# A change to a kernel

A Trainium2 kernel in Tile. Each change is traced through the code before it is run; then its result is given, and at the end why.

## The inputs

From the reference program:

~~~python
kernel_name = 'mk_conv_preact_d2_conv_nchw96_69f851'
~~~

The reference program's inputs, by name, type and shape:

~~~text
x: float32 [32, 96, 56, 56]
L0_conv_w1: float32 [576, 96, 1, 1]
L0_conv_b1: float32 [576]
L0_conv_g1: float32 [576]
L0_conv_be1: float32 [576]
L0_conv_m1: float32 [576]
L0_conv_v1: float32 [576]
L0_conv_w2: float32 [576, 1, 3, 3]
L0_conv_b2: float32 [576]
L0_conv_g2: float32 [576]
L0_conv_be2: float32 [576]
L0_conv_m2: float32 [576]
L0_conv_v2: float32 [576]
L0_conv_w3: float32 [96, 576, 1, 1]
L0_conv_b3: float32 [96]
L0_conv_g3: float32 [96]
L0_conv_be3: float32 [96]
L0_conv_m3: float32 [96]
L0_conv_v3: float32 [96]
L1_conv_conv0_w: float32 [32, 32, 3, 3]
L1_conv_conv0_b: float32 [32]
L1_conv_conv05_w: float32 [64, 64, 1, 1]
L1_conv_conv05_b: float32 [64]
L1_conv_conv1_w: float32 [64, 64, 1, 1]
L1_conv_conv1_b: float32 [64]
L1_conv_conv2_w: float32 [96, 96, 3, 3]
L1_conv_conv2_b: float32 [96]
L1_conv_alpha_w1: float32 [8, 32]
L1_conv_alpha_b1: float32 [8]
L1_conv_alpha_w2: float32 [1, 8]
L1_conv_alpha_b2: float32 [1]
L1_conv_gfreq_w1: float32 [8, 32]
L1_conv_gfreq_b1: float32 [8]
L1_conv_gfreq_w2: float32 [128, 8]
L1_conv_gfreq_b2: float32 [128]
L1_conv_gsp_w1: float32 [8, 32]
L1_conv_gsp_b1: float32 [8]
L1_conv_gsp_w2: float32 [64, 8]
L1_conv_gsp_b2: float32 [64]
L1_conv_gfft_w1: float32 [8, 32]
L1_conv_gfft_b1: float32 [8]
L1_conv_gfft_w2: float32 [128, 8]
L1_conv_gfft_b2: float32 [128]
~~~

## The kernel

This version passes the check below. Parts that the changes do not touch are left out, as marked.

~~~python
import math
from contextlib import ExitStack
import concourse.bass as bass
import concourse.tile as tile
from concourse import bass_isa, mybir
from concourse._compat import with_exitstack
from concourse.masks import make_identity
F32 = mybir.dt.float32
F32R = mybir.dt.float32r
BF16 = mybir.dt.bfloat16
FP8 = mybir.dt.float8e4
U8 = mybir.dt.uint8
U32 = mybir.dt.uint32
AF = mybir.ActivationFunctionType
ALU = mybir.AluOpType
AX = mybir.AxisListType
PSUM = bass.MemoryType.PSUM
C, H, W = 96, 56, 56
HW = H * W
HID = 576
NB = 5
NQ = HID // 32
HH, HN = H // 2, 14 * W // 2
PQ = 30
QS = (HH + 1) * PQ + 2
NCH = 7
CR = H // NCH
CN = CR * W
G = 32
L = 57
MAGIC = 1.5 * 2.0**23
TWO_PI = 6.283185
BN_EPS = 1e-5
SLACK = 0.3
GO_F, GI_FR, GI_FI = 0, 64, 192
GO_S, GI_S = 320, 352
GO_T, GI_TR, GI_TI = 480, 544, 672
NG = 800
def blk(b):
    return 128 if b < NB - 1 else HID - 128 * (NB - 1)
def view(ap, offset, dims):
    return bass.AP(ap.tensor, ap.offset + offset, [list(ap.ap[0])] + [list(d) for d in dims])
class Step:
    def __init__(self, run, key=None, after=(), psum=None, until=None, **work):
        self.run, self.key, self.after, self.work = run, key, dict(after), work
        self.psum, self.until = psum, until
def arrange(streams, loose, buffers, lead, B):
    free = {"pe": 0.0}
    done = {}
    held = {k: [0.0] * n for k, n in buffers.items()}
    total = [sum(sum(x.work.values()) for x in q) for q in streams]
    at, spent = [0] * len(streams), [0.0] * len(streams)
    asleep = {}
    awake = []
    def ready(x):
        return max([done[k] + lag for k, lag in x.after.items()], default=0.0)
    def stages(x):
        t = ready(x)
        if x.psum:
            t = max(t, held[x.psum][0])
        for eng, w in x.work.items():
            t = max(t, free.get(eng, 0.0))
            yield eng, t, t + w
            t += w
    def settle(x):
        lacking = [k for k in x.after if k not in done]
        if lacking:
            asleep.setdefault(lacking[0], []).append(x)
        else:
            awake.append(x)
    def issue(x):
        end = ready(x)
        for eng, t, end in list(stages(x)):
            free[eng] = end
            if x.psum and eng == x.until:
                held[x.psum] = held[x.psum][1:] + [end]
        x.run()
        if x.key is not None:
            done[x.key] = end
            for y in asleep.pop(x.key, []):
                settle(y)
    for x in loose:
        settle(x)
    while awake or any(at[n] < len(q) for n, q in enumerate(streams)):
        due = [x for x in awake if ready(x) <= free["pe"]]
        options = []
        for n, q in enumerate(streams):
            if at[n] < len(q) and all(k in done for k in q[at[n]].after):
                starts = [t for _, t, _ in stages(q[at[n]])] or [0.0]
                slack = SLACK if "pe" in q[at[n]].work else 10 * SLACK
                options.append((max(starts[0] - free["pe"] - slack, 0.0), spent[n] / total[n] + lead[n] / B, n))
        if due or not options:
            x = min(due or awake, key=ready)
            awake.remove(x)
            issue(x)
            continue
        _, _, n = min(options)
        x = streams[n][at[n]]
        at[n] += 1
        spent[n] += sum(x.work.values())
        issue(x)
@with_exitstack
def block_kernel(ctx: ExitStack, tc: tile.TileContext, out: bass.AP, a: dict):
    nc = tc.nc
    x_in = a["x"]
    B = x_in.shape[0]
    cp = ctx.enter_context(tc.tile_pool(name="const", bufs=1))
    xp = ctx.enter_context(tc.tile_pool(name="xp", bufs=3))
    p2 = ctx.enter_context(tc.tile_pool(name="p2", bufs=2))
    ps0 = ctx.enter_context(tc.tile_pool(name="ps0", bufs=2, space=PSUM))
    ps1 = ctx.enter_context(tc.tile_pool(name="ps1", bufs=4, space=PSUM))
    dp = ctx.enter_context(tc.tile_pool(name="dram", bufs=2, space=bass.MemoryType.DRAM))
    def bank(pool, name):
        return pool.tile([128, 512], F32, tag="bank", name=name)
    def pair(name):
        return ps0.tile([128, 2, 512], F32, tag="pair", name=name)
    groups = ((0, 2 * G), (G, G), (2 * G, 0))
    xts = {}
    def load(i):
        xt = xp.tile([C, HW], F32, tag="x", name=f"x{i}")
        for p, c in groups:
            nc.sync.dma_start(out=xt[p : p + G, :], in_=x_in[i, c : c + G].rearrange("c h w -> c (h w)"))
        xts[i] = xt
    load(0)
    def const(name, eng=nc.scalar):
        src = a[name]
        t = cp.tile(list(src.shape), F32, tag=name, name=name)
        eng.dma_start(out=t, in_=src)
        return t
    gmat = const("gmat")
    with tc.tile_pool(name="prep", bufs=1) as pp:
        def load_tmp(name):
            src = a[name]
            t = pp.tile(list(src.shape), F32, tag=name, name=name)
            nc.scalar.dma_start(out=t, in_=src)
            return t
        def quantise(w, p, name, dst=None):
            nc.scalar.activation(w, w, AF.Tanh)
            mx = pp.tile([p, 1], F32, tag=f"mx{name}", name=f"mx{name}")
            nc.vector.tensor_reduce(mx, w, AX.X, ALU.max, apply_absolute_value=True)
            am = pp.tile([p, 1], F32, tag=f"am{name}", name=f"am{name}")
            nc.gpsimd.partition_all_reduce(am, mx, p, bass_isa.ReduceOp.max)
            rc = pp.tile([p, 1], F32, tag=f"rc{name}", name=f"rc{name}")
            nc.vector.tensor_scalar(am, am, 2.0, None, ALU.mult)
            nc.vector.reciprocal(rc, am)
# ... lines 146 to 148 left out
            nc.vector.tensor_scalar(w, w, 15.0, None, ALU.subtract)
            if dst is not None:
                nc.vector.tensor_copy(dst, w, saturate=False)
        w1 = cp.tile([C, 128 * NB], F32R, tag="w1r", name="w1r")
        nc.vector.memset(w1[:, HID:].bitcast(F32), 0.0)
# ... lines 154 to 157 left out
        w3 = cp.tile([128, NB * C], FP8, tag="w3q", name="w3q")
# ... lines 159 to 161 left out
        for g in range(NQ):
            d = cp.tile([128, 4, 128], FP8, tag=f"dw{g}", name=f"dw{g}")
            nc.vector.tensor_tensor(
# ... lines 165 to 167 left out
                ALU.mult,
                saturate=False,
            )
            dw.append(d)
        v5 = load_tmp("vec576")
        v4 = load_tmp("vec32")
        v3 = load_tmp("vec96")
        def batchnorm(v, p, at, n, name):
            col = lambda k: v[:, at + k * n : at + (k + 1) * n]
            s = cp.tile([p, n], F32, tag=f"s{name}", name=f"s{name}")
            o = cp.tile([p, n], F32, tag=f"o{name}", name=f"o{name}")
            nc.vector.tensor_scalar(s, col(4), BN_EPS, None, ALU.add)
            nc.scalar.activation(s, s, AF.Sqrt)
            nc.vector.reciprocal(s, s)
            nc.vector.tensor_tensor(s, s, col(1), ALU.mult)
            nc.vector.tensor_tensor(o, col(0), col(3), ALU.subtract)
            nc.vector.tensor_tensor(o, o, s, ALU.mult)
            nc.vector.tensor_tensor(o, o, col(2), ALU.add)
            return s, o
        A1, B1 = batchnorm(v5, 128, 0, NB, "1")
        nc.vector.tensor_scalar(A1, A1, 16.0, None, ALU.mult)
        nc.vector.tensor_scalar(B1, B1, 16.0 * 15.0, 7.5, ALU.mult, ALU.add)
        A2, B2 = batchnorm(v4, 128, 0, NQ, "2")
        nc.vector.tensor_scalar(A2, A2, 16.0 * 512.0 / 15.0, None, ALU.mult)
        nc.vector.tensor_scalar(B2, B2, 16.0 * 15.0, 7.5, ALU.mult, ALU.add)
        A3, B3 = batchnorm(v3, C, 0, 1, "3")
        nc.vector.tensor_scalar(A3, A3, 512.0 / 225.0, None, ALU.mult)
        def signed(name, factor):
            w = const(name)
            f = load_tmp(factor)
            nc.vector.tensor_tensor(w, w, f, ALU.mult)
            return w
        raw = load_tmp("wc")
        wc = cp.tile([C, 6, 3 * C], F32, tag="wcw", name="wcw")
        tap = lambda k: raw[:, 3 * C * k : 3 * C * (k + 1)]
        sm = pp.tile([C, 3 * C], F32, tag="wsum", name="wsum")
        nc.vector.tensor_scalar(wc[:, 0, :], tap(0), 1.0 / 4, None, ALU.mult)
        nc.gpsimd.tensor_copy(wc[:, 5, :], tap(2))
        nc.vector.tensor_tensor(sm, tap(0), tap(2), ALU.add)
        for k, op in ((1, ALU.add), (2, ALU.subtract)):
            nc.vector.tensor_tensor(wc[:, k, :], sm, tap(1), op)
            nc.vector.tensor_scalar(wc[:, k, :], wc[:, k, :], -1.0 / 6, None, ALU.mult)
        nc.vector.scalar_tensor_tensor(sm, tap(2), 4.0, tap(0), ALU.mult, ALU.add)
        for k, f in ((3, 2.0), (4, -2.0)):
            nc.vector.scalar_tensor_tensor(wc[:, k, :], tap(1), f, sm, ALU.mult, ALU.add)
            nc.vector.tensor_scalar(wc[:, k, :], wc[:, k, :], 1.0 / 24, None, ALU.mult)
        cw1 = signed("cw1", "coef1")
        bias1 = signed("bias1", "bcoef1")
        cw2 = signed("cw2", "coef2")
    p1 = ctx.enter_context(tc.tile_pool(name="p1", bufs=1))
    p3 = ctx.enter_context(tc.tile_pool(name="p3", bufs=3))
    ident32 = const("ident32")
    e57t, e2t, e2 = const("e57t"), const("e2t"), const("e2")
    ee = const("ee")
    hil2 = const("hil2")
    freq, turn = const("freq"), const("turn")
    pat, bias2 = const("pat"), const("bias2")
    mw1, mb1, mw2 = const("mw1"), const("mb1"), const("mw2")
    mwa, mba = const("mwa"), const("mba")
    w0, b0 = const("w0p"), const("b0")
    bc = const("bc")
    mhalf = cp.tile([C, 1], F32, tag="mhalf", name="mhalf")
    nc.vector.memset(mhalf, -0.5)
    q1s = []
    for k in range(2):
        t = cp.tile([128, 4, QS], FP8, tag=f"q1s{k}", name=f"q1s{k}")
        nc.gpsimd.memset(t, 0.0)
        q1s.append(t)
    q2 = []
    for b in range(NB):
        t = cp.tile([128, 4, 2 * HN], FP8, tag=f"q2_{b}", name=f"q2_{b}")
        if b == NB - 1:
            nc.gpsimd.memset(t, 0.0)
        q2.append(t)
    s0 = cp.tile([128, QS], F32, tag="s0", name="s0")
    nc.gpsimd.memset(s0, 0.0)
    cat = cp.tile([C, H + 2, W + 2], F32, tag="cat", name="cat")
    nc.gpsimd.memset(cat, 0.0)
    def group_stats(s, stats, name):
        def first():
            mv = p2.tile([C, 2], F32, tag="mv", name=f"mv{name}")
            st = p2.tile([C, 4], F32, tag="st", name=f"st{name}")
            mean, rstd, gap, d = (st[:, k : k + 1] for k in range(4))
            s["mean"], s["rstd"], s["gap"], s["dev"] = mean, rstd, gap, d
            nc.vector.bn_aggr(mv, stats().rearrange("p c s -> p (c s)"))
            pm = bank(ps1, f"pm{name}")
            nc.tensor.matmul(pm[:C, 0:1], gmat, mv[:, 0:1], start=True, stop=True)
            nc.vector.tensor_copy(mean, pm[:C, 0:1])
            nc.vector.tensor_tensor(d, mv[:, 0:1], mean, ALU.subtract)
            s["t"] = p2.tile([C, 1], F32, tag="gt", name=f"gt{name}")
            nc.vector.scalar_tensor_tensor(s["t"], d, d, mv[:, 1:2], ALU.mult, ALU.add)
        def second():
            pv = bank(ps1, f"pv{name}")
            nc.tensor.matmul(pv[:C, 0:1], gmat, s["t"], start=True, stop=True)
            ve = p2.tile([C, 1], F32, tag="ve", name=f"ve{name}")
            nc.vector.tensor_scalar(ve, pv[:C, 0:1], 1e-5, None, ALU.add)
            nc.gpsimd.tensor_tensor(s["rstd"], ve, mhalf, ALU.pow)
            nc.vector.tensor_tensor(s["gap"], s["dev"], s["rstd"], ALU.mult)
        return first, second
    def quant_act(ps, scale, offset, dst, whole):
        nc.scalar.activation(dst, ps, AF.Relu, bias=offset, scale=scale)
        w = whole.bitcast(U32)
        nc.vector.tensor_scalar(w, w, 4, 0x0F0F0F0F, ALU.logical_shift_right, ALU.bitwise_and)
    stats2 = {}
    loose = []
    def layer0(i):
        s = {"d": {}}
        def parity(u, half=None):
            if half is None:
                return view(xts[i], W * (u // 2) + u % 2, [[2 * W, HH], [2, HH]])
            return view(xts[i], W * (u // 2) + u % 2 + 2 * W * 14 * half, [[2 * W, 14], [2, HH]])
        first, second = group_stats(s, lambda: s["bn"], f"a{i}")
        def count(j):
            if j == 0:
                s["bn"] = p2.tile([C, NCH, 6], F32, tag="bn", name=f"bn{i}")
            nc.vector.bn_stats(s["bn"][:, j, :], xts[i][:, j * CN : (j + 1) * CN])
        def norm():
            mean, rstd = s["mean"], s["rstd"]
            stats2[i] = p2.tile([C, 8, 6], F32, tag="bn2", name=f"bn2{i}")
            ab = p2.tile([C, 2], F32, tag="ab", name=f"ab{i}")
            nc.vector.tensor_scalar(ab[:, 0:1], rstd, 1.0, None, ALU.add)
            nc.vector.tensor_scalar(ab[:, 1:2], mean, rstd, None, ALU.mult)
            nc.vector.tensor_tensor(ab[:, 1:2], B3, ab[:, 1:2], ALU.subtract)
            s["ab"] = ab
            s["hi"] = p1.tile([C, 4, 2 * HN], F32R, tag="hi", name=f"hi{i}")
            s["lo"] = p1.tile([C, 4, 2 * HN], F32R, tag="lo", name=f"lo{i}")
        def split(u):
            v = p1.tile([C, 2 * HN], F32, tag="v", name=f"v{i}_{u}")
            nc.vector.tensor_scalar(
                v.rearrange("p (h w) -> p h w", w=HH), parity(u), s["mean"], s["rstd"], ALU.subtract, ALU.mult
            )
            nc.scalar.copy(s["hi"][:, u, :], v)
            nc.gpsimd.tensor_tensor(s["lo"][:, u, :], v, s["hi"][:, u, :].bitcast(F32), ALU.subtract)
            if u == 3:
                nc.gpsimd.tensor_scalar(xts[i], xts[i], s["ab"][:, 0:1], s["ab"][:, 1:2], ALU.mult, ALU.add)
        def expand(b, u):
            k = blk(b)
            ps = pair(f"pe{i}_{b}_{u}")
            for half in range(2):
                for n, part in enumerate((s["hi"], s["lo"])):
                    nc.tensor.matmul(
                        ps[:, half, :HN],
                        w1[:, 128 * b : 128 * (b + 1)],
                        part[:, u, HN * half : HN * (half + 1)],
                        start=(n == 0),
                        stop=(n == 1),
# ... lines 314 to 316 left out
            dst = view(q.bitcast(U8), PQ * (u // 2) + u % 2, [[14 * PQ, 2], [PQ, 14], [1, HH]])
            src = ps[:k, :, :HN].rearrange("p a (h w) -> p a h w", w=HH)
            quant_act(src, A1[:k, b : b + 1], B1[:k, b : b + 1], dst, q)
        def leave(b, u):
            n = blk(b) // 32
            if u == 0:
                s["sd", b] = dp.tile([n, 32, 4, QS], FP8, tag=f"sd{n}", name=f"sd{i}_{b}")
            q = q1s[(NB * i + b) % 2]
            nc.sync.dma_start(out=s["sd", b][:, :, u, :].rearrange("g c n -> c g n"), in_=q[: blk(b), u, :])
        def enter(b, h):
            d = p3.tile([128, 2, QS], FP8, tag="d", name=f"d{i}_{b}_{h}")
            src = s["sd", b][2 * h : 2 * h + 2].rearrange("g c u n -> (c u) g n")
            nc.sync.dma_start(out=d, in_=src)
            for g in range(2):
                s["d"][b, 2 * h + g] = d[:, g, :]
        def depthwise(b, g):
            n = 4 * b + g
            ps = pair(f"pd{i}_{n}")
            for half in range(2):
                for t in range(4):
                    nc.tensor.matmul(
                        ps[:, half, :HN],
                        dw[n][:, t, :],
                        view(s["d"][b, g], PQ * (14 * half + t // 2) + t % 2, [[PQ, 14], [1, HH]]),
# ... lines 341 to 343 left out
            q = p3.tile([128, 2 * HN], FP8, tag="q2s", name=f"q2s{i}_{n}")
            quant_act(ps[:, :, :HN], A2[:, n : n + 1], B2[:, n : n + 1], q.bitcast(U8).rearrange("p (a n) -> p a n", n=HN), q)
            s["q", b, g] = q
        def leave2(b, g):
            n = blk(b) // 32
            if g == 0:
                s["gd", b] = dp.tile([32, n, 4, 2 * HN], FP8, tag=f"gd{n}", name=f"gd{i}_{b}")
            nc.sync.dma_start(out=s["gd", b][:, g], in_=s["q", b, g])
        def enter2(b):
            nc.sync.dma_start(out=q2[b][: blk(b)], in_=s["gd", b].rearrange("c g u n -> (c g) u n"))
        def project(u):
            ps = pair(f"pp{i}_{u}")
            for half in range(2):
                for b in range(NB):
                    nc.tensor.matmul(
                        ps[:C, half, :HN],
                        w3[:, b * C : (b + 1) * C],
                        q2[b][:, u, HN * half : HN * (half + 1)],
                        start=(b == 0),
                        stop=(b == NB - 1),
                    )
            for half in range(2):
                part = parity(u, half)
                src = ps[:C, half, :HN].rearrange("p (h w) -> p h w", w=HH)
                nc.vector.scalar_tensor_tensor(part, src, A3, part, ALU.mult, ALU.add)
        def stats(j):
            nc.vector.bn_stats(stats2[i][:, j, :], xts[i][:, j * 392 : (j + 1) * 392])
        groups_of = lambda b: range(blk(b) // 32)
        K = lambda *k: (i,) + k
        head = [Step(lambda: i and load(i), K("load"), {(i - 3, "store"): 2.0} if i >= 3 else {}, sp=1.5)]
        head += [Step(lambda j=j: count(j), after={K("load"): 8.0}, dve=0.6) for j in range(NCH)]
        head += [
            Step(first, K("first"), after={K("load"): 8.0}, pe=0.2, dve=1.2),
            Step(second, K("second"), after={K("first"): 0.3}, pe=0.2, dve=0.4),
            Step(norm, K("norm"), {K("second"): 1.2, (i - 1, "e", NB - 1, 3): 0.0}, dve=0.5),
        ]
        head += [Step(lambda u=u: split(u), K("split", u), dve=0.7, act=0.85, pool=1.7) for u in range(4)]
        head[-1].work["pool"] += 4.7
        body = []
        for b in range(NB):
            part = [
                Step(lambda b=b, u=u: expand(b, u), K("e", b, u), after={K("split", u): 0.2}, psum="pair", until="act", pe=0.8, act=1.0, dve=0.3)
                for u in range(4)
            ]
            body.append(part)
        deep = [
            [
# ... lines 391 to 420 left out
    def layer1(i):
        s = {}
        first, second = group_stats(s, lambda: stats2[i], f"b{i}")
        def norm():
            mean, rstd = s["mean"], s["rstd"]
            s["F"] = p1.tile([G * 3 + 2, HW], F32, tag="F", name=f"F{i}")
            nc.vector.tensor_scalar(
                s["F"][2 * G : 3 * G], xts[i][G : 2 * G], mean[G : 2 * G], rstd[G : 2 * G], ALU.subtract, ALU.mult
            )
        def leave_x():
            s["xd"] = dp.tile([G, HW], F32, tag="xd", name=f"xd{i}")
            nc.sync.dma_start(out=s["xd"], in_=s["F"][2 * G : 3 * G])
        def enter_x():
            s["xh"] = p1.tile([H, G, W], F32, tag="h", name=f"xh{i}")
            nc.sync.dma_start(out=s["xh"], in_=s["xd"].rearrange("c (h w) -> h c w", w=W))
        def norm1():
            mean, rstd = s["mean"], s["rstd"]
            s["T"] = p1.tile([128, HW], F32, tag="torus", name=f"torus{i}")
            nc.vector.tensor_scalar(s["T"][:G], xts[i][:G], mean[:G], rstd[:G], ALU.subtract, ALU.mult)
        def norm0(u):
            mean, rstd = s["mean"], s["rstd"]
            nc.vector.tensor_scalar(
                view(s0[32 * u : 32 * u + 32], PQ * (u // 2) + u % 2, [[PQ, HH], [1, HH]]),
                view(xts[i][2 * G : C], W * (u // 2) + u % 2, [[2 * W, HH], [2, HH]]),
                mean[2 * G : C],
                rstd[2 * G : C],
                ALU.subtract,
                ALU.mult,
            )
        def hidden():
            ph = bank(ps1, f"ph{i}")
            nc.tensor.matmul(ph[:G, 0:1], mw1, s["gap"], start=True, stop=True)
            hid = p2.tile([G + 1, 1], F32, tag="hid", name=f"hid{i}")
            nc.gpsimd.memset(hid[G : G + 1], 1.0)
            nc.scalar.activation(hid[:G], ph[:G, 0:1], AF.Relu, bias=mb1, scale=1.0)
            s["hid"] = hid
        def gate_row():
            hid = s["hid"]
            row = p1.tile([1, NG], F32, tag="Z", name=f"row{i}")
            s["row"] = row
            for lo, hi in ((0, GO_T), (GO_T, NG)):
                pg = bank(ps1, f"pg{i}_{lo}")
                nc.tensor.matmul(pg[0:1, : hi - lo], hid, mw2[:, lo:hi], start=True, stop=True)
                nc.vector.tensor_copy(row[:, lo:hi], pg[0:1, : hi - lo])
            pa = bank(ps1, f"pa{i}")
            nc.tensor.matmul(pa[: 2 * L, 0:1], mwa, hid[:G], start=True, stop=True)
            s["al"] = p2.tile([2 * L, 1], F32, tag="al", name=f"al{i}")
            nc.scalar.activation(s["al"], pa[: 2 * L, 0:1], AF.Sigmoid, bias=mba, scale=1.0)
        def gates():
# ... lines 470 to 476 left out
            sg = p1.tile([128, 288], F32, tag="sg", name=f"sg{i}")
            nc.scalar.activation(sg, po[:, 0:288], AF.Sigmoid)
            tmp = p1.tile([128, 256], F32, tag="gtmp", name=f"gtmp{i}")
# ... lines 480 to 486 left out
            g1 = p2.tile([128, 64], F32, tag="g1", name=f"g1{i}")
            nc.vector.tensor_reduce(g1, view(tmp, 0, [[4, 64], [1, 4]]), AX.X, ALU.add)
            nc.vector.tensor_tensor(g1, g1, bias1, ALU.add)
            tm2 = p1.tile([128, 128], F32, tag="gtmp", name=f"gtm2{i}")
# ... lines 491 to 496 left out
            g2 = p2.tile([128, 32], F32, tag="g2", name=f"g2{i}")
            nc.vector.tensor_reduce(g2, view(tm2, 0, [[4, 32], [1, 4]]), AX.X, ALU.add)
            g0 = p1.tile([128, 512], F32, tag="g0", name=f"g0{i}")
# ... lines 500 to 504 left out
            tab = p2.tile([2 * L, 4, L], F32, tag="tab", name=f"tab{i}")
            rnd = p1.tile([2 * L, 4 * L], F32, tag="gtmp", name=f"rnd{i}")
# ... lines 507 to 514 left out
        def forward_h(g):
            if g == 0:
                s["u"] = p1.tile([2 * W, 16, L], F32, tag="u", name=f"u{i}")
            ps = bank(ps1, f"pf{i}_{g}")
            for k in range(8):
                c = 2 * (8 * g + k)
                lhs = s["xh"][:, c : c + 2, :].rearrange("p c w -> p (c w)")
                nc.tensor.matmul(ps[: 2 * W, L * k : L * (k + 1)], lhs, e57t, start=True, stop=True)
            dst = s["u"][:, 8 * g : 8 * g + 8, :].rearrange("p k l -> p (k l)")
            nc.scalar.copy(dst, ps[: 2 * W, : 8 * L])
        def forward_w(g):
            if g == 0:
                s["cs"] = p1.tile([2 * L, 17, 2, L], F32, tag="cs", name=f"cs{i}")
# ... lines 528 to 531 left out
            U = ps[: 2 * L, : 8 * L].rearrange("p (k l) -> p k l", l=L)
# ... lines 533 to 537 left out
        def inverse_w(g):
            if g == 0:
                s["v"] = p1.tile([2 * L, 17, 2 * W], F32, tag="u", name=f"v{i}")
            n = 4 if g < 4 else 1
            ps = bank(ps1, f"pi{i}_{g}")
            for k in range(n):
                lhs = s["cs"][:, 4 * g + k].rearrange("p q l -> p (q l)")
                nc.tensor.matmul(ps[: 2 * L, 2 * W * k : 2 * W * (k + 1)], lhs, e2, start=True, stop=True)
            dst = s["v"][:, 4 * g : 4 * g + n, :].rearrange("p k w -> p (k w)")
            nc.scalar.copy(dst, ps[: 2 * L, : 2 * W * n])
        def inverse_h(g):
            if g == 0:
                s["pq"] = p1.tile([2 * H, G + 1, W], F32, tag="h", name=f"pq{i}")
            n = 448 if g < 4 else W
            ps = bank(ps1, f"pv{i}_{g}")
            src = s["v"].rearrange("p k w -> p (k w)")[:, 448 * g : 448 * g + n]
            nc.tensor.matmul(ps[: 2 * H, :n], e2, src, start=True, stop=True)
            dst = s["pq"].rearrange("p c w -> p (c w)")[:, 448 * g : 448 * g + n]
            nc.vector.tensor_copy(dst, ps[: 2 * H, :n])
        def leave_pq():
            s["pd"] = dp.tile([2 * H, G + 1, W], F32, tag="pd", name=f"pd{i}")
            nc.sync.dma_start(out=s["pd"], in_=s["pq"])
        def enter_pq():
            for q in range(2):
                src = s["pd"][H * q : H * (q + 1)]
                nc.sync.dma_start(
                    out=s["F"][G * q : G * (q + 1)].rearrange("c (h w) -> c h w", w=W),
                    in_=src[:, :G, :].rearrange("h c w -> c h w"),
                )
                nc.sync.dma_start(
                    out=s["F"][3 * G + q : 3 * G + q + 1].rearrange("c (h w) -> c h w", w=W),
                    in_=src[:, G : G + 1, :].rearrange("h c w -> c h w"),
                )
        def rows(j):
            return slice(1 + CR * j, 1 + CR * (j + 1))
        def mix_f(h):
            sq = p1.tile([128, 2, HN], F32, tag="Z", name=f"sq{i}_{h}")
# ... lines 575 to 591 left out
        def transpose(g):
            if g == 0:
                s["xt"] = p1.tile([2 * W, H // 2, G], F32, tag="xt", name=f"xt{i}")
            ps = bank(ps1, f"pt{i}_{g}")
            for k in range(14):
                at = (28 * g + 2 * k) * W
                nc.tensor.transpose(ps[: 2 * W, G * k : G * (k + 1)], s["T"][:G, at : at + 2 * W], ident32)
            dst = s["xt"][:, 14 * g : 14 * g + 14, :].rearrange("p k c -> p (k c)")
            nc.vector.tensor_copy(dst, ps[: 2 * W, : 14 * G])
# ... lines 601 to 615 left out
        def reverse(q):
            src, dst = s["T"][: 2 * G], s["T"][2 * G :]
            if q == 0:
                nc.gpsimd.tensor_copy(dst[:, 0:1], src[:, 0:1])
                nc.gpsimd.tensor_copy(dst[:, 1:W], view(src, W - 1, [[-1, W - 1]]))
                nc.gpsimd.tensor_copy(view(dst, W, [[W, H - 1]]), view(src, HW - W, [[-W, H - 1]]))
            h = max(14 * q, 1)
            n = 14 * q + 14 - h
            nc.scalar.copy(
                view(dst, W * h + 1, [[W, n], [1, W - 1]]), view(src, W * (H - h) + W - 1, [[-W, n], [-1, W - 1]])
            )
        def mix_t(h):
# ... lines 628 to 635 left out
            for j in range(4):
                r = 1 + 14 * j + 7 * h
                src = ps[G * j : G * (j + 1), :HN].rearrange("p (h w) -> p h w", w=W)
                dst = cat[:G, r : r + 7, 1 : 1 + W]
                if j % 2:
                    nc.vector.tensor_copy(dst, src)
                else:
                    nc.scalar.copy(dst, src)
        def spatial(half):
            ps = bank(ps1, f"ps{i}_{half}")
            for t in range(4):
                nc.tensor.matmul(
                    ps[:, :HN],
                    s["g0"][:, 128 * t : 128 * (t + 1)],
                    view(s0, PQ * (14 * half + t // 2) + t % 2, [[PQ, 14], [1, HH]]),
# ... lines 651 to 653 left out
            for u in range(4):
# ... lines 655 to 658 left out
                )
                src = ps[32 * u : 32 * u + 32, :HN].rearrange("p (h w) -> p h w", w=HH)
                nc.scalar.activation(dst, src, AF.Identity, bias=b0[2 * G : C], scale=1.0)
        catf = cat.rearrange("p h w -> p (h w)")
        def winograd(half, part):
            if part == 0:
                s["V", half] = p1.tile([C, 6, 7 * (W + 2)], F32, tag=("torus", "F")[half], name=f"V{i}_{half}")
                s["T"] = p1.tile([C, 4, 7 * (W + 2)], F32, tag="cs", name=f"T{i}_{half}")
            V, T = s["V", half], s["T"]
            pitch = W + 2
            d = lambda j: view(catf, pitch * (28 * half + j), [[4 * pitch, 7], [1, pitch]])
            rows3 = lambda t: t.rearrange("p (q w) -> p q w", w=pitch)
            t = lambda k: T[:, k, :]
            v = lambda k: V[:, k, :]
            def stt(o, a, f, b):
                nc.vector.scalar_tensor_tensor(o, a, f, b, ALU.mult, ALU.add)
            def tt(o, a, b, op=ALU.subtract):
                nc.vector.tensor_tensor(o, a, b, op)
# ... lines 677 to 681 left out
            elif part == 1:
# ... lines 683 to 685 left out
                stt(v(4), t(3), -2.0, t(2))
            else:
                tt(rows3(t(0)), d(0), d(2))
                stt(v(0), t(0), 4.0, t(2))
                tt(rows3(t(1)), d(5), d(3))
                stt(v(5), t(3), -4.0, t(1))
        def final(half, k):
            V = s["V", half][:, k, :].rearrange("p (q w) -> p q w", w=W + 2)
            ps = bank(ps1, f"pc{i}_{half}_{k}")
            for dx in range(3):
                nc.tensor.matmul(
                    ps[:C, :HN],
                    wc[:, k, C * dx : C * (dx + 1)],
                    V[:, :, dx : dx + W],
                    start=(dx == 0),
                    stop=(dx == 2),
                )
            m = ps[:C, :HN]
            if k in (1, 3):
                if k == 1:
                    s["mc"] = p1.tile([C, 2, HN], F32, tag="xt", name=f"mc{i}_{half}")
                c = s["mc"][:, k // 2, :]
                if k == 1:
                    nc.scalar.activation(c, m, AF.Identity, bias=bc, scale=1.0)
                else:
                    nc.scalar.copy(c, m)
                s["m"] = c
                return
            def row(j):
                return view(xts[i], W * (28 * half + j), [[4 * W, 7], [1, W]])
            t3 = lambda t: t.rearrange("p (q w) -> p q w", w=W)
            def add(j, t):
                nc.vector.tensor_tensor(row(j), row(j), t3(t), ALU.add)
            if k in (2, 4):
                if k == 2:
                    s["md"] = p1.tile([C, 4, HN], F32, tag="cs", name=f"md{i}_{half}")
# ... lines 722 to 724 left out
            if k == 4:
                a, b, c, e = (s["md"][:, q, :] for q in range(4))
                y = p1.tile([C, 2, HN], F32, tag="Z", name=f"my{i}_{half}")
# ... lines 728 to 734 left out
            if k in (0, 5):
                j = 0 if k == 0 else 3
                nc.vector.tensor_tensor(row(j), row(j), t3(m), ALU.add)
        def store():
            for p, c in groups:
                nc.sync.dma_start(out=out[i, c : c + G].rearrange("c h w -> c (h w)"), in_=xts[i][p : p + G, :])
        def each(w, f, n):
            return [(w, lambda k=k: f(k)) for k in range(n)]
        K = lambda *k: (i, 1) + k
        S = Step
        q = [
            S(first, K("first"), {(i, "stats", 7): 0.3}, pe=0.2, dve=1.2),
            S(second, K("second"), {K("first"): 0.3}, pe=0.2, dve=0.4),
            S(norm, K("norm"), {K("second"): 1.2, (i - 1, 1, "c", 1, 5): 0.0} if i else {K("second"): 1.2}, dve=1.9),
            S(norm1, K("norm1"), dve=1.9),
            S(hidden, K("hidden"), {K("second"): 1.2}, pe=0.3, act=0.3),
        ]
        q += [S(lambda u=u: norm0(u), K("norm0"), dve=0.7) for u in range(4)]
        q += [
            S(lambda: transpose(0), K("t", 0), {K("norm1"): 0.2}, psum="bank", until="dve", pe=2.1, dve=0.6),
            S(gate_row, K("row"), {K("hidden"): 0.2}, pe=2.8, act=1.6, dve=1.1),
            S(lambda: transpose(1), K("t", 1), {K("norm1"): 0.2}, psum="bank", until="dve", pe=2.1, dve=0.6),
            S(gates, K("gates"), {K("row"): 0.2}, pe=2.2, act=3.5, dve=4.5),
            S(lambda: hilbert(0), None, {K("t", 0): 0.2}, psum="bank", until="dve", pe=2.0, act=1.0, dve=1.1),
            S(lambda: hilbert(1), K("h"), {K("t", 1): 0.2}, psum="bank", until="dve", pe=2.0, act=1.0, dve=1.1),
        ]
        q += [S(lambda g=g: forward_h(g), K("fh", g), {K("xh"): 4.0}, psum="bank", until="act", pe=2.9, act=0.55) for g in range(2)]
        q += [
            S(lambda g=g: forward_w(g), K("fw", g), {K("fh", g): 0.2, K("gates"): 0.5}, psum="bank", until="dve", pe=0.8, dve=1.3)
            for g in range(2)
        ]
        iw = [
            S(lambda g=g: inverse_w(g), K("iw", g), {K("fw", g // 2 if g < 4 else 1): 0.2}, psum="bank", until="act", pe=1.7, act=0.5)
            for g in range(5)
        ]
        ih = [S(lambda g=g: inverse_h(g), K("ih", g), {K("iw", g): 0.2}, psum="bank", until="dve", pe=0.8, dve=0.55) for g in range(5)]
        q += [iw[0], iw[1], ih[0], iw[2], ih[1], iw[3], ih[2], iw[4], ih[3], ih[4]]
        q += [S(lambda k=k: reverse(k), K("rev"), {K("h"): 0.2}, act=0.85) for k in range(4)]
        q += [S(lambda h=h: spatial(h), K("s", h), {K("gates"): 0.2}, psum="bank", until="act", pe=2.8, act=2.5) for h in range(2)]
        q += [
            S(lambda h=h: mix_t(h), K("mt", h), {K("rev"): 0.2}, "bank", "dve", pe=0.9, act=1.2, dve=1.2) for h in range(2)
        ]
        mf = [
            S(lambda h=h: mix_f(h), K("mf", h), {K("pq"): 8.0}, "bank", "act", pe=1.5, act=2.8, dve=0.6, pool=2.0)
            for h in range(2)
        ]
        win = [
            S(lambda h=h, k=k: winograd(h, k), K("win", h, k), {K("mf", 1): 0.2}, dve=2.3)
            for h in range(2)
            for k in range(3)
        ]
        q += mf + win
        for h in range(2):
            for n, k in enumerate((1, 2, 3, 4, 0, 5)):
                work = {1: dict(act=0.55), 3: dict(act=0.55), 2: dict(dve=1.1), 4: dict(dve=5.5)}.get(k, dict(dve=0.55))
                q.append(S(lambda h=h, k=k: final(h, k), K("c", h, k), {K("win", h, n // 2): 0.2}, "bank", list(work)[0], pe=2.05, **work))
        loose.extend([
            S(leave_x, K("xd"), {K("norm"): 0.0}, sp=0.6),
            S(enter_x, K("xh"), {K("xd"): 3.0}, sp=0.6),
            S(leave_pq, K("pd"), {K("ih", 4): 0.0}, sp=0.6),
            S(enter_pq, K("pq"), {K("pd"): 4.0}, sp=2.0),
            S(store, (i, "store"), {K("c", 1, 5): 0.0}, sp=1.5),
        ])
        return q
    head, body, rest = [], [], []
    for i in range(B):
        h, b = layer0(i)
        head += h
        body += b
        rest += layer1(i)
    for x in head[:13]:
        x.after.pop((-1, "e", NB - 1, 3), None)
    arrange([head, body, rest], loose, {"pair": 2, "bank": 4}, [-0.8, 0.0, 1.15], B)
def _eigenvectors(n):
    import numpy as np
    s = np.zeros(n, dtype=np.float64)
    s[1] = 1.0
    s[n - 1] = 1.0
    idx = (np.arange(n)[:, None] - np.arange(n)[None, :]) % n
    S = s[idx] + np.diag(np.fft.fft(s).real)
    r = n // 2
    P = np.zeros((n, n))
    P[0, 0] = 1.0
    P[r, r] = 1.0
    for i in range(1, r):
        P[i, i] = 1 / math.sqrt(2)
        P[i, n - i] = 1 / math.sqrt(2)
    for i in range(r + 1, n):
        P[i, i] = -1 / math.sqrt(2)
        P[i, n - i] = 1 / math.sqrt(2)
    CS = P @ S @ P.T
    h = n // 2 + 1
    ec, vc = np.linalg.eigh(CS[:h, :h])
    es, vs = np.linalg.eigh(CS[h:, h:])
    vc = vc[:, np.argsort(-ec)]
    vs = vs[:, np.argsort(-es)]
    SC2 = P @ np.vstack([vc, np.zeros((n - h, h))])
    SS2 = P @ np.vstack([np.zeros((h, n - h)), vs])
    E = np.zeros((n, n + 1))
    E[:, 0 : n + 1 : 2] = SC2
    E[:, 1:n:2] = np.hstack([SS2, np.zeros((n, 1))])[:, : n // 2]
    return np.delete(E, n - 1, axis=1).astype(np.float32)
def _constants():
    import numpy as np
    f = np.float32
    perm = np.r_[64:96, 32:64, 0:32]
    k = {}
    group = perm // 3
    k["gmat"] = ((group[:, None] == group[None, :]) / 3.0).astype(f)
    k["ident32"] = np.eye(32, dtype=f)
    E = np.fft.fftshift(_eigenvectors(H), axes=1)
    e57 = np.zeros((L, W), f)
    e57[:55], e57[56] = E[:55], E[55]
    k["e57t"] = np.ascontiguousarray(e57.T)
    k["e2"], k["e2t"] = np.kron(np.eye(2), e57).astype(f), np.kron(np.eye(2), e57.T).astype(f)
    col = e57.astype(np.float64).sum(1)
    k["ee"] = np.tile(np.outer(col, col), (2, 1)).astype(f)
    n = np.arange(W)
# ... lines 853 to 858 left out
    kk = np.arange(1, W // 2)
    pat[1] = -(2.0 / W) * np.sin(2 * np.pi * kk[:, None] * n / W).sum(0)
    k["pat"] = pat.astype(f)
    l = np.arange(L)
    sums = np.tile(l[:, None] + l[None, :], (2, 1))
    k["freq"] = np.concatenate([0.5 * sums, 0.5 * sums, 0.25 * sums, 0.25 * sums], axis=1).astype(f)
    k["turn"] = np.tile(np.array([0.25, 0.0, 0.25, 0.0]), (2 * L, 1)).astype(f)
    k["eye32"] = np.repeat(np.eye(32, dtype=f), 4, axis=0)
    k["mask2"] = _taps(np.ones((HID, 3, 3), f))
    rr, ir, ri, ii = np.eye(4) / 2
    coef1 = np.zeros((4, 32, 2, 32, 4))
    for row, (re, im) in ((0, (rr - ii, ri + ir)), (1, (-ri - ir, rr - ii)), (2, (rr + ii, ir - ri))):
        coef1[row, :, 0], coef1[row, :, 1] = re, im
    k["coef1"] = coef1.reshape(128, 256).astype(f)
    bco = np.zeros((128, 2, 32))
# ... lines 874 to 876 left out
    coef2 = np.zeros((4, 32, 32, 4))
    for rep, c in enumerate((rr + ii, ri - ir, rr - ii, ri + ir)):
        coef2[rep] = c
    k["coef2"] = coef2.reshape(128, 128).astype(f)
    return perm, k
def _groups():
    import numpy as np
    rows = []
    for b in range(NB):
        n = blk(b) // 32
        rows += [128 * b + n * np.arange(32) + g for g in range(n)]
    return np.stack(rows)
def _taps(w):
    import numpy as np
    t = np.zeros((32, 4, NQ, 4, 4), np.float32)
    w = w[_groups()].transpose(1, 0, 2, 3)
    for u in range(4):
        for sh in range(4):
            for o in range(4):
                dy = 2 * (sh // 2) - u // 2 - o // 2
                dx = 2 * (sh % 2) - u % 2 - o % 2
                if abs(dy) <= 1 and abs(dx) <= 1:
                    t[:, u, :, sh, o] = w[:, :, dy + 1, dx + 1]
    return t.reshape(128, NQ * 16)
def _dense_taps(w):
    import numpy as np
    t = np.zeros((4, G, 4, 4, G), np.float32)
    for u in range(4):
        for sh in range(4):
            for o in range(4):
                dy = 2 * (sh // 2) - u // 2 - o // 2
                dx = 2 * (sh % 2) - u % 2 - o % 2
                if abs(dy) <= 1 and abs(dx) <= 1:
                    t[u, :, sh, o] = w[:, :, dy + 1, dx + 1].T
    return t.reshape(128, 512)
def _layout(inputs):
    import numpy as np
    f = np.float32
    perm, k = _constants()
    g0 = lambda n: np.asarray(inputs["L0_conv_" + n])
    g1 = lambda n: np.asarray(inputs["L1_conv_" + n])
    def hidden(v):
        p = np.zeros((NB * 128,) + v.shape[1:], f)
        p[:HID] = v
        return np.moveaxis(p.reshape((NB, 128) + v.shape[1:]), 0, 1)
    k["x"] = np.asarray(inputs["x"])
    k["w1"] = g0("w1")[:, perm, 0, 0].T
# ... lines 924 to 930 left out
    def by_parts(w):
        return w[:, :, 0, 0].reshape(2, G, 2, G).transpose(3, 1, 2, 0).reshape(G, G, 4)
    cw1 = np.zeros((4, 32, 2, 32, 4), f)
    cw1[:] = by_parts(g1("conv05_w"))[None, :, None]
# ... lines 935 to 939 left out
    k["cw2"] = np.tile(by_parts(g1("conv1_w"))[None], (4, 1, 1, 1)).reshape(128, 128)
# ... lines 941 to 943 left out
    mw1, mw2 = np.zeros((C, 32), f), np.zeros((33, NG), f)
    for n, name in enumerate(mlps):
        mw1[start[name] : start[name] + G, 8 * n : 8 * n + 8] = g1(name + "_w1").T
    k["mw1"] = mw1
    k["mb1"] = np.concatenate([g1(n + "_b1") for n in mlps])[:, None]
    at = [("gfreq", 0, 64, GO_F), ("gsp", 0, 32, GO_S), ("gfft", 0, 64, GO_T)]
    for rep in (0, 32, 64):
        at += [("gfreq", 64, 96, GI_FR + rep), ("gfreq", 96, 128, GI_FI + rep)]
    for rep in (0, 32, 64, 96):
        at += [("gfft", 64, 96, GI_TR + rep), ("gfft", 96, 128, GI_TI + rep)]
    for rep in (0, 32, 64, 96):
        at += [("gsp", 32, 64, GI_S + rep)]
    for name, lo, hi, to in at:
        n = mlps.index(name)
        mw2[8 * n : 8 * n + 8, to : to + hi - lo] = g1(name + "_w2")[lo:hi].T
# ... lines 959 to 963 left out
    k["mba"] = np.tile(g1("alpha_b2")[None], (2 * L, 1))
    k["w0p"] = _dense_taps(g1("conv0_w"))
    k["b0"] = np.tile(g1("conv0_b"), 3)[:, None]
    k["wc"] = g1("conv2_w")[perm][:, perm].transpose(1, 2, 3, 0).reshape(C, 9 * C)
    k["bc"] = g1("conv2_b")[perm][:, None]
    return k
def kernel(**inputs):
    import numpy as np
    import concourse.bacc as bacc
    from concourse.bass_utils import run_bass_kernel_spmd as run
    nc = bacc.Bacc("TRN2", target_bir_lowering=False, num_devices=1)
    arrays, args = {}, {}
    for name, v in _layout(inputs).items():
        v = np.ascontiguousarray(v)
        arrays[f"in_{name}_dram"] = v
        args[name] = nc.dram_tensor(f"in_{name}_dram", v.shape, mybir.dt.from_np(v.dtype), kind="ExternalInput").ap()
    out = nc.dram_tensor("out_0_dram", arrays["in_x_dram"].shape, F32, kind="ExternalOutput").ap()
# ... lines 981 to 985 left out
~~~

## The check

Each version is built for the chip and then run in the instruction-level simulator with its race detector on. The run must end, and the outputs must be finite and agree with the reference within bounds. A version can fail by a data race, a semaphore race, a deadlock, NaN or inf, wrong values, a read of memory that it has not written, or a refusal by the build. The simulator fills memory that was never written with NaN and refuses most reads of bytes that still belong to an earlier tile. Tile gives a tile its slot at its first write; tiles of one tag take their slots in the order in which the code first writes them, while other ready work may be reordered; a deadlock over slots is found when the kernel is built.

## Change 1, to the kernel above

~~~diff
--- before.py
+++ after.py
@@ -1,3 +1,5 @@
+import functools
+import heapq
 import math
 from contextlib import ExitStack
 import concourse.bass as bass
@@ -40,6 +42,177 @@
     return 128 if b < NB - 1 else HID - 128 * (NB - 1)
 def view(ap, offset, dims):
     return bass.AP(ap.tensor, ap.offset + offset, [list(ap.ap[0])] + [list(d) for d in dims])
+class Pool:
+    def __init__(self, pool, name, bufs, tiles):
+        self.pool, self.name, self.bufs, self.tiles = pool, name, bufs, tiles
+    def tile(self, shape, dtype, tag, name):
+        t = self.pool.tile(shape, dtype, tag=tag, name=name)
+        self.tiles[t.tensor.name if hasattr(t, "tensor") else t.name] = (self.name, tag, self.bufs)
+        return t
+def _bytes(dtype):
+    return {"float32": 4, "float32r": 4, "uint32": 4, "int16": 2, "bfloat16": 2}.get(str(dtype).split(".")[-1], 1)
+def _count(a):
+    n = 1
+    for _, k in a.ap[1:]:
+        n *= k
+    return n
+@functools.lru_cache(maxsize=None)
+def _bits(start, dims, size):
+    v = (1 << size) - 1
+    for step, n in reversed(dims):
+        if n == 1 or step == 0:
+            continue
+        if step < 0:
+            start += step * (n - 1)
+        width, block, have, at, out = abs(step) * size, v, 1, 0, 0
+        while n:
+            if n & 1:
+                out |= block << (at * width)
+                at += have
+            block |= block << (have * width)
+            have, n = 2 * have, n >> 1
+        v = out
+    return v << (start * size)
+class Order:
+    SKIP = {"UnconditionalBranch", "TilePoolBoundary", "TileRelease", "Drain", "EventSemaphore"}
+    def __init__(self, insts, tiles):
+        self.ins = [i for i in insts if i.opcode not in self.SKIP]
+        self.eng = [str(i.engine).rsplit(".", 1)[-1] for i in self.ins]
+        self.access = [
+            [(a.bass_ap, w) for w, l in ((0, i.ins), (1, i.outs)) for a in l if hasattr(a, "bass_ap")] for i in self.ins
+        ]
+        self.tiles = {k: v[0] for k, v in tiles.items()}
+        self.needs(tiles)
+        self.model()
+    def needs(self, tiles):
+        self.pred = [set() for _ in self.ins]
+        past, users, tags, early = {}, {}, {}, set()
+        for k, access in enumerate(self.access):
+            for a, w in access:
+                m, size = a.tensor.name, _bytes(a.dtype)
+                pitch, n = a.ap[0]
+                dram = m not in tiles and m.startswith(("in_", "out_")) or m in tiles and tiles[m][0] == "dram"
+                if dram:
+                    low = a.offset + sum(min(st * (c - 1), 0) for st, c in a.ap)
+                    high = a.offset + sum(max(st * (c - 1), 0) for st, c in a.ap) + 1
+                    box = (0, 1, low * size, high * size, -1)
+                else:
+                    bits = _bits(a.offset % pitch, tuple(map(tuple, a.ap[1:])), size)
+                    box = (a.offset // pitch, a.offset // pitch + n, 0, 1, bits)
+                if m not in past:
+                    past[m] = []
+                    if m in tiles:
+                        pool, tag, bufs = tiles[m]
+                        row = tags.setdefault((pool, tag), [])
+                        if len(row) >= bufs:
+                            self.pred[k] |= users[row[-bufs]]
+                        elif pool in ("p1", "p3"):
+                            self.pred[k] |= early
+                        row.append(m)
+                if not dram and m not in tiles:
+                    early.add(k)
+                kept = []
+                for q, r, v in past[m]:
+                    if q != k and (w or v) and r[0] < box[1] and box[0] < r[1] and r[2] < box[3] and box[2] < r[3] and r[4] & box[4]:
+                        self.pred[k].add(q)
+                        inside = r[4] == box[4] or box[4] >= 0 and not r[4] & ~box[4]
+                        if w and inside and box[0] <= r[0] and r[1] <= box[1] and box[2] <= r[2] and r[3] <= box[3]:
+                            continue
+                    kept.append((q, r, v))
+                past[m] = kept + [(k, box, w)]
+                users.setdefault(m, set()).add(k)
+    def model(self):
+        self.took, self.lag, self.port = [], [], []
+        for i, e, access in zip(self.ins, self.eng, self.access):
+            outs, ins = [a for a, w in access if w], [a for a, w in access if not w]
+            n = max([_count(a) for a, _ in access], default=1)
+            psum = [self.tiles.get(a.tensor.name, "")[:2] == "ps" for a in ins]
+            wide = [a for a in ins if _count(a) > 1]
+            lag = {"PE": 0.2, "Pool": 0.08}.get(e, 0.04)
+            port = False
+            if i.opcode == "DMACopy":
+                took = 0.55 if e == "SP" else 0.4
+                size = _bytes(outs[0].dtype)
+                for _, c in outs[0].ap:
+                    size *= c
+                lag = 1.1 + size / 250e3
+                for a in (outs[0], ins[0]):
+                    run = _bytes(a.dtype)
+                    for step, c in reversed(a.ap):
+                        if step * _bytes(a.dtype) == run or c == 1:
+                            run *= c
+                        else:
+                            break
+                    if run < 512:
+                        lag += size / 150e3
+                        break
+                if ins[0].tensor.name.startswith("in_x"):
+                    lag += 2.5
+            elif e == "PE":
+                cols = _count(ins[0])
+                full = all(str(a.dtype) == "dt.float32" for a in ins)
+                took = max(cols * (3.4 if i.is_transpose else 4.0 if full else 1.0) / 2350.0, 0.06 if full else 0.03)
+                if full and outs[0].ap[0][1] == G and cols >= HN:
+                    took /= 4
+            elif e == "Activation":
+                out = _count(outs[0])
+                took = 0.1 + out / 960.0 + (0.08 if out > 700 and psum[0] else 0.13 if out < 8 else 0.0)
+            elif e == "DVE":
+                port = n > 8 and not any(psum)
+                if port and i.opcode == "TensorScalarPtr" and len(wide) == 1:
+                    took = 0.15 + n / 1920.0 + (0.12 if n >= 700 else 0.0)
+                else:
+                    port = port and len(wide) > 1
+                    took = (0.14 if n > 8 else 0.16) + n / 960.0
+            elif e == "Pool":
+                port = True
+                took = 0.1 + n * (2.25 if len(wide) > 1 else 1.1) / 1000.0 if n > 8 else 0.5
+            else:
+                took = 0.1
+            self.took.append(took)
+            self.lag.append(lag)
+            self.port.append(port)
+    def schedule(self):
+        n = len(self.ins)
+        then, lacks, ready, rank = [[] for _ in range(n)], [0] * n, [0.0] * n, [0.0] * n
+        for k, p in enumerate(self.pred):
+            lacks[k] = len(p)
+            for q in p:
+                then[q].append(k)
+        for k in reversed(range(n)):
+            rank[k] = -(self.took[k] + max([self.lag[k] - rank[q] for q in then[k]], default=0.0))
+        engines = sorted(set(self.eng))
+        free, held = dict.fromkeys(engines, 0.0), dict.fromkeys(("DVE", "Pool"), 0.0)
+        soon, now, out = ({e: [] for e in engines} for _ in range(3))
+        for k in range(n):
+            if not lacks[k]:
+                heapq.heappush(soon[self.eng[k]], (0.0, k))
+        for _ in range(n):
+            t, e = min(
+                (free[e] if now[e] else max(free[e], soon[e][0][0]), e) for e in engines if now[e] or soon[e]
+            )
+            while soon[e] and soon[e][0][0] <= t:
+                k = heapq.heappop(soon[e])[1]
+                heapq.heappush(now[e], (rank[k], k))
+            k = heapq.heappop(now[e])[1]
+            if self.port[k]:
+                t = max(t, held["Pool" if e == "DVE" else "DVE"])
+                held[e] = t + self.took[k]
+            free[e] = t + self.took[k]
+            out[e].append(k)
+            for q in then[k]:
+                alike = self.eng[q] == e and self.ins[k].opcode != "DMACopy"
+                ready[q] = max(ready[q], free[e] + (0.0 if alike else self.lag[k]))
+                lacks[q] -= 1
+                if not lacks[q]:
+                    heapq.heappush(soon[self.eng[q]], (ready[q], q))
+        self.end = max(free.values())
+        return out
+    def hold(self, tc):
+        info = mybir.DependencyInfo(mybir.DependencyClass.NoSync, mybir.DependencyReason.DATA)
+        for row in self.schedule().values():
+            for a, b in zip(row, row[1:]):
+                tc.add_manual_dep(self.ins[b], self.ins[a].name, info, reason="order")
 class Step:
     def __init__(self, run, key=None, after=(), psum=None, until=None, **work):
         self.run, self.key, self.after, self.work = run, key, dict(after), work
@@ -104,12 +277,13 @@
     nc = tc.nc
     x_in = a["x"]
     B = x_in.shape[0]
-    cp = ctx.enter_context(tc.tile_pool(name="const", bufs=1))
-    xp = ctx.enter_context(tc.tile_pool(name="xp", bufs=3))
-    p2 = ctx.enter_context(tc.tile_pool(name="p2", bufs=2))
-    ps0 = ctx.enter_context(tc.tile_pool(name="ps0", bufs=2, space=PSUM))
-    ps1 = ctx.enter_context(tc.tile_pool(name="ps1", bufs=4, space=PSUM))
-    dp = ctx.enter_context(tc.tile_pool(name="dram", bufs=2, space=bass.MemoryType.DRAM))
+    tiles = {}
+    cp = Pool(ctx.enter_context(tc.tile_pool(name="const", bufs=1)), "const", 1, tiles)
+    xp = Pool(ctx.enter_context(tc.tile_pool(name="xp", bufs=3)), "xp", 3, tiles)
+    p2 = Pool(ctx.enter_context(tc.tile_pool(name="p2", bufs=2)), "p2", 2, tiles)
+    ps0 = Pool(ctx.enter_context(tc.tile_pool(name="ps0", bufs=2, space=PSUM)), "ps0", 2, tiles)
+    ps1 = Pool(ctx.enter_context(tc.tile_pool(name="ps1", bufs=4, space=PSUM)), "ps1", 4, tiles)
+    dp = Pool(ctx.enter_context(tc.tile_pool(name="dram", bufs=2, space=bass.MemoryType.DRAM)), "dram", 2, tiles)
     def bank(pool, name):
         return pool.tile([128, 512], F32, tag="bank", name=name)
     def pair(name):
@@ -214,8 +388,8 @@
         cw1 = signed("cw1", "coef1")
         bias1 = signed("bias1", "bcoef1")
         cw2 = signed("cw2", "coef2")
-    p1 = ctx.enter_context(tc.tile_pool(name="p1", bufs=1))
-    p3 = ctx.enter_context(tc.tile_pool(name="p3", bufs=3))
+    p1 = Pool(ctx.enter_context(tc.tile_pool(name="p1", bufs=1)), "p1", 1, tiles)
+    p3 = Pool(ctx.enter_context(tc.tile_pool(name="p3", bufs=3)), "p3", 3, tiles)
     ident32 = const("ident32")
     e57t, e2t, e2 = const("e57t"), const("e2t"), const("e2")
     ee = const("ee")
@@ -805,6 +979,7 @@
     for x in head[:13]:
         x.after.pop((-1, "e", NB - 1, 3), None)
     arrange([head, body, rest], loose, {"pair": 2, "bank": 4}, [-0.8, 0.0, 1.15], B)
+    Order(nc.cur_bb.bb.instructions, tiles).hold(tc)
 def _eigenvectors(n):
     import numpy as np
     s = np.zeros(n, dtype=np.float64)
~~~

### Trace

1. The diff, hunk by hunk.
- Imports of `functools` and `heapq`: host Python only.
- `Pool`: wraps six pools, later also `p1` and `p3`, and records name → (pool, tag, bufs). Shapes, dtypes and tags pass through.
- `_bytes`, `_count`, `_bits`: host arithmetic on access patterns.
- `Order.needs`: builds predecessor sets. `Order.model` gives durations. `schedule` makes one list per engine. `hold` adds NoSync edges along each list.
- Pool creation: same names, bufs and spaces, wrapped.
- After `arrange(...)`: `Order(nc.cur_bb.bb.instructions, tiles).hold(tc)`.

No engine instruction, buffer, bank, shape or index is added. Only issue order per engine changes.

2. Wrapper calls. `pool.tile([128, 512], F32, tag="bank", name=name)`, `ps0.tile(..., tag="pair", ...)`, `cp.tile(list(src.shape), F32, tag=name, name=name)`: all printed calls through wrapped pools pass shape, dtype, `tag=` and `name=`, which is the wrapper's signature. `pp` stays unwrapped and is entered in its own `with`. Sizes are unchanged, so no space sum is due.

3. Can the host code throw? `_bytes` maps unknown dtypes to 1, right for FP8 and U8. In `model`, `psum[0]` is reached only when `out > 700`, and each printed activation or scalar copy has an input. `_bits` with `n == 1 or step == 0` skips the dim; a negative step, as in `reverse`'s `[[-1, W - 1]]`, moves `start` back by 54, so from 55 to 1, which is non-negative. For `[-W, H - 1]` from 3080 the start falls to 56. The two-dim reversal, `[[-W, n], [-1, W - 1]]`, handles the innermost first and keeps `start` at the lowest element. Shifts stay non-negative.

4. Is `_bits` exact? For step 2, n = 3, size 4: v = 15, width 8; the first bit places one block at 0 and have becomes 1; block doubles to two; the second bit puts two blocks at 8 and 16. Result: blocks at 0, 8, 16. Correct.

5. Do the predecessors keep data order? For each access the test is overlap of partitions and byte bits with `(w or v)`, so RAW, WAR and WAW all enter. An older record is dropped only if a write covers it wholly, and the newer write then stands for it, having depended on it. Reads never drop anything. DRAM uses a min–max byte box, which is conservative. Edges always point from a smaller index to a larger one, so `needs` is acyclic and `schedule` is a linear order that respects it. Missing records could only arise from an operand without `bass_ap`; the printed lines do not settle that.

6. Races? NoSync edges add no waits and remove none. Tile still tracks RAW, WAR and WAW itself and emits its own semaphores after ordering. If `hold` asked for an order against a Tile dependency, the result would be a cycle, not a race. The rest is therefore a question of cycles.

7. Slots with one buffer. `p1` tags, e.g. "cs" carrying `cs`, `T`, `md`, `T` again: the second tile has len(row) = 1 ≥ 1, so `pred |= users[row[-1]]`, every use recorded so far. Later uses of the older tile that depend on the newer one would already deadlock. Tag "F": `F{i}`, then `V{i}_1`, then `F{i+1}`, the same chain. These are totally ordered.

8. Slots with several buffers. For "bank", bufs 4: tiles 0 to 3 have no slot edge; tile 4 awaits users of tile 0; tile 5 those of tile 1. In a middle trip tile n awaits n−4. Question: can the list put tile n+1's first write before tile n's? Nothing in `needs` joins these two: `rank` and `ready` decide. If `pm` waits for `bn_aggr` while a `pf` matmul is ready, the engine takes the latter. So code order of first writes within a tag is not kept by an edge here. The same holds for "pair" and for `p3` tags.

9. Does step 8 starve slots? Each residue class modulo bufs is a chain, so live tiles never exceed bufs in the made order: four classes, one live tile each, last trip included. With slots handed out at first write from a free pool, a slot is therefore always found. If first writes of a tag are instead strictly tied to code order, the chained list contradicts that tie, and a cycle at build follows. A preference among ready work would yield to the edges; a fixed tie would not. This remains the open risk.

10. Prep memory. `p1` and `p3` open after `prep` closes and may take its bytes. `elif pool in ("p1", "p3"): self.pred[k] |= early` covers the first tile of each slot; `early` holds users of `pp` tiles, none of which are in `tiles`. All prep work is earlier in code. Later tiles inherit through the chains of steps 7 and 8. No contradiction with the pool's release.

11. Bank-level ties. Tile serialises two engines in one bank, while `needs` looks at bytes and partitions. In `mix_t`, ACT copies j = 0, 2 and DVE j = 1, 3 from one bank. A reversed pair on ACT would oppose j0 → j1 → j2. Ties in `now` fall to the lower k, and j = 0 feeds the earlier winograd rows no later than j = 2 (row 29 is also within half 0's reach through `d(5)`). So rank does not plainly reverse them, though the left-out lines of winograd decide the rank exactly. Other printed bank reads are by one engine per tile.

12. PSUM accumulation. `final` and `project` accumulate on the same bytes, so WAW edges keep start before stop. `forward_h`, `inverse_w` use start=True, stop=True on disjoint columns; the Trainium skill's PSUM page says start clears bits, not data, so reordering those single matmuls changes no sums. In `expand` each half has its own bank. The groups in `gates` and `hilbert` are left out.

13. DMA order. DMA completion is not issue order by the Trainium skill's DMA page, but each reader has a byte-overlap edge and Tile's semaphore, so a moved issue never removes the wait. No new operand needs a legality check.

14. Weighing: values and races are unaffected, since only edges consistent with data order are added. The riskiest point is same-tag first writes of "bank" and "pair" (step 8), bounded by `users[row[-bufs]]`, which keeps a slot free in the made order. The forecast is a pass, with a deadlock over slots as the main alternative.

Verdict before the run: it passes the check (chance of passing: 60 in 100).

### Result

The version deadlocked.

~~~text
DeadlockException: Deadlock detected!
Tile x3_1895 (needed by I-1897, InstDMACopy from kernel.py::296) is waiting for a slot of tag 'x' of pool 'xp' (bufs=3); all of that tag's slots are held by x0_72, x1_344, x2_762.
If the tiles on a line above must be live at the same time, raise bufs= for their tag or give some of them another tag.
  line 1156, in kernel: with tile.TileContext(nc) as tc:
~~~

## Trying a fix

The message has `x3_1895` waiting at I-1897 for tag 'x', whose three slots belong to `x0_72`, `x1_344` and `x2_762`. `load` fills a tile with three DMAs on disjoint partitions. In `needs`, `self.pred[k] |= users[row[-bufs]]` runs only under `if m not in past`, so only the first DMA of x3 follows the users of x0. The other two overlap nothing, are ready at time 0, and enter the SP list before `store` of x0. `hold` then ties that store behind them, while they need its slot. Every access must therefore follow its tile's first one, which already follows the displaced users. First accesses within a tag also need code order. `needs` is the place: it covers `pair` halves and `bank` columns too.

~~~diff
--- before.py
+++ after.py
@@ -88,4 +88,5 @@
         self.pred = [set() for _ in self.ins]
         past, users, tags, early = {}, {}, {}, set()
+        first = {}
         for k, access in enumerate(self.access):
             for a, w in access:
@@ -105,4 +106,6 @@
                         pool, tag, bufs = tiles[m]
                         row = tags.setdefault((pool, tag), [])
+                        if row:
+                            self.pred[k].add(first[row[-1]])
                         if len(row) >= bufs:
                             self.pred[k] |= users[row[-bufs]]
@@ -110,4 +113,7 @@
                             self.pred[k] |= early
                         row.append(m)
+                        first[m] = k
+                elif m in tiles and first[m] != k:
+                    self.pred[k].add(first[m])
                 if not dram and m not in tiles:
                     early.add(k)
~~~

All three DMAs of x3 now follow every user of x0, its store included, and tiles of a tag start in code order. The new edges run from smaller to larger indices and `first[m] != k` bars a self-edge, so no cycle arises within `needs`. No space is added. What may still show is a bank-level tie of Tile against the byte-level order, as in `mix_t`, or an operand that `needs` does not see. A pass is likelier. Chance of passing: 77 in 100.

The patched version deadlocked.

~~~text
DeadlockException: Deadlock detected!
  line 1162, in kernel: with tile.TileContext(nc) as tc:
~~~

### A second try, on top of the first

The run names no slot any more: the fault of the first try is gone, and a deadlock that it likely hid now shows. The message is cut to `Deadlock detected!` and line 1162, so the cycle has to be inferred. Within a PSUM tile Tile keeps accesses to one bank in code order: two engines are serialised, reads included, and TensorE accesses keep queue order. `needs` joins only accesses that share partitions and bytes and of which one writes. In `inverse_w` the matmuls write disjoint columns of one bank and read different slices of `cs`; in `mix_t` ACT and DVE read disjoint partitions. `schedule` may reverse such pairs, and the edges of `hold` then likely close a cycle with Tile's. A repair has to keep code order among all accesses of one PSUM tile; `needs` covers the left-out readers too.

~~~diff
--- before.py
+++ after.py
@@ -101,4 +101,6 @@
                     bits = _bits(a.offset % pitch, tuple(map(tuple, a.ap[1:])), size)
                     box = (a.offset // pitch, a.offset // pitch + n, 0, 1, bits)
+                    if m in tiles and tiles[m][0] in ("ps0", "ps1"):
+                        box, w = (0, 128, 0, 1, -1), 1
                 if m not in past:
                     past[m] = []
~~~

Each PSUM access now conflicts with the previous one of its tile, so matmuls and readers keep code order there, which agrees with any bank-level tie. The edges still run forward, so `needs` stays acyclic, and no space is added. The risk is that the cut message hides another source: an SBUF tie coarser than the bit masks, or an operand without `bass_ap`. The printed columns and partitions make the bank tie the likeliest. Chance of passing: 66 in 100.

The patched version passed the check.

The run confirms the two patches together, not on a chip; none of their hunks was tested alone. The second cures a deadlock that the first left, but which tiles formed that cycle stays a guess, partly at left-out readers. "`needs` joins only accesses that share partitions and bytes" is false: slot and `first` edges join others too. The second try also names `inverse_w`: between two TensorE accesses to one bank Tile adds nothing beyond queue order, but a reversed pair of matmuls goes against that queue order; another tie is the one between engines, as between ACT and DVE in `mix_t`. Chaining a whole tile over-orders: it also orders the two banks of `pair` against each other, which no bank tie asks for. Between engines that extra order stays in the host's plan, since `hold` ties only instructions of one engine.

## Why change 1 failed

By the check's text a slot is taken at a tile's first write, and it is freed only after the last use of the tile that held it; an order imposed on the host must hold back every access of the new tile. Within a PSUM tile Tile also serialises two engines that access one bank, and TensorE accesses to one bank keep queue order. The second deadlock likely comes from an order against such a tie; the pass of the second patch agrees with that, but no message names a tile. The passing kernel had no per-engine chain, and its `"load"` step was emitted after `(i - 3, "store")`.

On a chip. The build stops while the instructions are being ordered, so no program exists and nothing reaches a chip.

The trace in hindsight. Step 9 went wrong: "live tiles never exceed bufs in the made order". It assumed that the edge on a tile's first access in code holds back all its accesses. Running `needs` over one `load(3)` would have shown two DMAs with empty predecessor sets. Steps 2 to 13 never ran "xp".

Step 5 stands for data order between recorded accesses. Step 7's "totally ordered" and step 10's "No contradiction" fail as step 9 does: `users` and `early` reach only the first access. Step 7 also gives the order of tag "cs" wrongly: `mf + win` puts both `T` tiles before both `md` tiles, though nothing turns on it.

Step 8 saw a second gap, unordered first writes within a tag; the patched version closes it with `first[row[-1]]`, but no run tested that line alone.

Step 11 named a kind of tie that the second deadlock may point to, then let it go on ranks in `mix_t` and readers "by one engine per tile". It rested there on ranks that, as it says itself, left-out lines decide, and the readers in those lines were not checked. Whether the `mix_t` pair was the one reversed is not shown.

Step 14 repeats step 9's error in "which keeps a slot free in the made order", and it looked for the risk in "bank" and "pair" while the first run stopped on "x". Step 4's result is right, but it is `at`, not `have`, that becomes 1 there.

To carry over. When a host-side scheduler fixes issue order under Tile, check that its slot-reuse edge reaches every access of the new tile, above all where several DMAs fill disjoint parts of it and only the first one recorded carries the edge. Check that the first writes of one tag keep code order, and that the order agrees with the one Tile holds between engines and in the TensorE queue within a PSUM bank, which byte overlap does not show.
